# A change to a kernel

A Trainium2 kernel in Tile for eight cores. Each change is traced through the code before it is run; then its result is given, and at the end why.

## The inputs

From the reference program:

~~~python
kernel_name = 'mk_macaron_d1_jaxref_r8_ea59f0'
~~~

The reference program's inputs, by name, type and shape, before any split over the cores:

~~~text
L0_attn_hidden_states: bfloat16 [8, 256, 256]
L0_attn_in_proj_w: bfloat16 [1408, 256]
L0_attn_conv_w: bfloat16 [512, 1, 4]
L0_attn_conv_b: bfloat16 [512]
L0_attn_dt_proj_w: bfloat16 [512, 128]
L0_attn_dt_proj_b: bfloat16 [512]
L0_attn_A_log: bfloat16 [512, 16]
L0_attn_D_param: bfloat16 [512]
L0_attn_out_proj_w: bfloat16 [256, 512]
L0_attn_ln1_w: bfloat16 [256]
L0_attn_ln2_w: bfloat16 [256]
L0_attn_gate_w: bfloat16 [1024, 256]
L0_attn_up_w: bfloat16 [1024, 256]
L0_attn_down_w: bfloat16 [256, 1024]
L0_ffn_gate_w: bfloat16 [256, 32]
L0_ffn_wg: bfloat16 [32, 256, 96]
L0_ffn_wu: bfloat16 [32, 256, 96]
L0_ffn_wd: bfloat16 [32, 96, 256]
L0_ffn_sg: bfloat16 [256, 192]
L0_ffn_su: bfloat16 [256, 192]
L0_ffn_sd: bfloat16 [192, 256]
~~~

## The kernel

This version passes the check below. Parts that the changes do not touch are left out, as marked.

~~~python
from contextlib import ExitStack
from concourse import mybir
import concourse.bass as bass
FP32 = mybir.dt.float32
BF16 = mybir.dt.bfloat16
FP16 = mybir.dt.float16
AF = mybir.ActivationFunctionType
OP = mybir.AluOpType
AX = mybir.AxisListType
D = 256
T = 256
H = 128
NE = 32
FE = 96
NCH = NE * FE // 128
EPS = 1e-5
class Chunk:
    def __init__(self, idx, t0, n):
        self.idx, self.t0, self.n = idx, t0, n
        self.hf, self.p0 = t0 // H, t0 % H
        self.rows = slice(self.p0, self.p0 + n)
        self.ts = slice(t0, t0 + n)
        self.w = n + 2
        self.nil = 2 * H // n
        self.nt = 4 * self.nil
        self.nb = 16 // self.nil
    def tiles(self, t):
        return t[:, :self.nt * self.w].rearrange("p (a b) -> p a b", b=self.w)
def input_shard_spec():
    return {"L0_attn_hidden_states": (("core_a", "core_b", "hbm"), None, None)}
def kernel(tc, ins, outs):
# ... lines 32 to 34 left out
    with ExitStack() as es:
        const = es.enter_context(tc.tile_pool(name="const", bufs=1))
        wts = es.enter_context(tc.tile_pool(name="wts", bufs=1))
        work = es.enter_context(tc.tile_pool(name="work", bufs=2))
        small = es.enter_context(tc.tile_pool(name="small", bufs=2))
        big = es.enter_context(tc.tile_pool(name="big", bufs=1))
        ps = es.enter_context(tc.tile_pool(name="ps", bufs=5, space=bass.MemoryType.PSUM))
        dram = es.enter_context(tc.tile_pool(name="dram", bufs=1, space=bass.MemoryType.DRAM))
        psy = es.enter_context(tc.tile_pool(name="psy", bufs=1, space=bass.MemoryType.PSUM))
        def mm():
            return ps.tile([128, 512], FP32, name="mm", tag="mm")
        es.enter_context(tc.manual_schedule(engines={mybir.EngineType.Activation}))
        xb = const.tile([128, 2, D], BF16, name="xb")
        nc.sync.dma_start(out=xb[:], in_=x_in[0].rearrange("(tt p) d -> p tt d", p=128))
        gate_bf = const.tile([128, 2, NE], BF16, name="gate_bf")
        nc.sync.dma_start(out=gate_bf[:], in_=ins["L0_ffn_gate_w"][:, :].rearrange("(kc k) e -> k kc e", k=128))
        alog = const.tile([128, 4, 16], BF16, name="alog")
        wg_sb = wts.tile([128, 2, NE * FE], BF16, name="wg_sb")
        wu_sb = wts.tile([128, 2, NE * FE], BF16, name="wu_sb")
        wd_sb = wts.tile([128, NCH, D], BF16, name="wd_sb")
        sg_sb = wts.tile([128, 2, 192], BF16, name="sg_sb")
        su_sb = wts.tile([128, 2, 192], BF16, name="su_sb")
        sd_sb = wts.tile([96, 2, D], BF16, name="sd_sb")
        inpT = wts.tile([128, 2, 1408], BF16, name="inpT")
        dwT = wts.tile([128, 8, 256], BF16, name="dwT")
        owT = wts.tile([128, 4, 256], BF16, name="owT")
        dtwT = wts.tile([128, 1, 512], BF16, name="dtwT")
        convw_bc = work.tile([128, 2048], BF16, name="convw_bc", tag="sp", bufs=1)
        ln1 = const.tile([128, 2], BF16, name="ln1")
        ln2 = const.tile([128, 2], BF16, name="ln2")
        convb = const.tile([128, 4], BF16, name="convb")
        dtb = const.tile([128, 4], BF16, name="dtb")
        dpar = const.tile([128, 4], BF16, name="dpar")
        def load_experts(eg):
            for wsb, wkey in ((wg_sb, "L0_ffn_wg"), (wu_sb, "L0_ffn_wu")):
                for kc in range(2):
                    nc.sync.dma_start(
                        out=wsb[:, kc, eg * 768:(eg + 1) * 768].rearrange("k (e f) -> k e f", f=FE),
                        in_=ins[wkey][eg * 8:(eg + 1) * 8, kc * 128:(kc + 1) * 128, :].rearrange("e k f -> k e f"),
                    )
            nc.sync.dma_start(
                out=wd_sb[:, eg * 6:(eg + 1) * 6, :],
                in_=ins["L0_ffn_wd"][eg * 8:(eg + 1) * 8].rearrange("e f d -> (e f) d").rearrange("(c p) d -> p c d", p=128),
            )
# ... lines 79 to 91 left out
        def act_set(name):
            if cur_set[0] != name:
                nc.scalar.preload_act_table_set(name)
                cur_set[0] = name
        LNEXP, SILU, SOFTPLUS = "natural_log_exp_and_others", "silu_and_others", "softplus"
        act_set(LNEXP)
        ones_b = const.tile([128, 1], BF16, name="ones_b")
        nc.vector.memset(ones_b[:], 1.0)
        ident_f = const.tile([128, 128], FP32, name="ident_f")
        nc.gpsimd.affine_select(out=ident_f[:], in_=ones_b[:].to_broadcast([128, 128]), pattern=[[-1, 128]], compare_op=OP.is_equal, fill=0.0, base=0, channel_multiplier=1)
        ident_h = const.tile([128, 128], FP16, name="ident_h")
        nc.vector.tensor_copy(ident_h[:], ident_f[:])
        sel = const.tile([128, NE * FE], BF16, name="sel")
        nc.gpsimd.affine_select(out=sel[:], in_=ones_b[:].to_broadcast([128, 3072]), pattern=[[1, 3072]], compare_op=OP.is_ge, fill=0.0, base=0, channel_multiplier=-FE)
        nc.gpsimd.affine_select(out=sel[:], in_=sel[:], pattern=[[-1, 3072]], compare_op=OP.is_ge, fill=0.0, base=FE - 1, channel_multiplier=FE)
        for dst, key in ((ln1, "L0_attn_ln1_w"), (dtb, "L0_attn_dt_proj_b"), (convb, "L0_attn_conv_b"), (dpar, "L0_attn_D_param"), (ln2, "L0_attn_ln2_w")):
            nc.gpsimd.dma_start(out=dst[:], in_=ins[key][:].rearrange("(kc k) -> k kc", k=128))
        combT = [const.tile([128, H], FP16, name=f"combT{i}") for i in range(5)]
        for c in combT:
            nc.vector.memset(c[:], 0.0)
        a_f = const.tile([128, 4, 16], FP32, name="a_f")
        cw = const.tile([128, 4, 512], BF16, name="cw")
        repsel = const.tile([128, 8, 8, 16], FP16, name="repsel")
        nc.gpsimd.affine_select(out=repsel[:], in_=ones_b[:].unsqueeze(1).unsqueeze(1).to_broadcast([128, 8, 8, 16]), pattern=[[-16, 8], [0, 8], [-1, 16]], compare_op=OP.is_equal, fill=0.0, base=0, channel_multiplier=1)
        sel16 = const.tile([128, 48, 16], BF16, name="sel16")
        nc.gpsimd.affine_select(out=sel16[:], in_=ones_b[:].unsqueeze(1).to_broadcast([128, 48, 16]), pattern=[[-1, 48], [0, 16]], compare_op=OP.is_equal, fill=0.0, base=0, channel_multiplier=1)
        sely = const.tile([128, 16, 128], BF16, name="sely")
        nc.gpsimd.affine_select(out=sely[:], in_=ones_b[:].unsqueeze(1).to_broadcast([128, 16, 128]), pattern=[[128, 16], [-16, 128]], compare_op=OP.is_ge, fill=0.0, base=0, channel_multiplier=1)
        nc.gpsimd.affine_select(out=sely[:], in_=sely[:], pattern=[[-128, 16], [16, 128]], compare_op=OP.is_ge, fill=0.0, base=15, channel_multiplier=-1)
        ddiag = const.tile([128, 4, 128], BF16, name="ddiag")
        nc.gpsimd.affine_select(out=ddiag[:], in_=dpar[:].unsqueeze(2).to_broadcast([128, 4, 128]), pattern=[[0, 4], [-1, 128]], compare_op=OP.is_equal, fill=0.0, base=0, channel_multiplier=1)
        eps_t = const.tile([128, 2], FP32, name="eps_t")
        nc.vector.memset(eps_t[:, 0:1], EPS)
        nc.vector.memset(eps_t[:, 1:2], EPS * EPS)
        nhalf = const.tile([128, 2], FP32, name="nhalf")
        nc.vector.memset(nhalf[:], -0.5)
        tiny = const.tile([128, 1], FP32, name="tiny")
        nc.vector.memset(tiny[:], 1e-20)
        gate_f = const.tile([128, 2, NE], FP32, name="gate_f")
        nc.vector.tensor_copy(gate_f[:], gate_bf[:])
        cvec = {}
        for nm, t_, n in (("ln1", ln1, 2), ("ln2", ln2, 2), ("convb", convb, 4), ("dtb", dtb, 4)):
            f = const.tile([128, n], FP32, name=nm + "f")
            nc.vector.tensor_copy(f[:], t_[:])
            cvec[nm] = f
        CH = [Chunk(0, 0, 128), Chunk(1, 128, 64), Chunk(2, 192, 64)]
        NA, NB, WMAX = 8, 2, 16 * 66
        dA = [big.tile([128, WMAX], FP32, name=f"dA{i}") for i in range(NA)]
        bbuf = [big.tile([128, WMAX], BF16, name=f"bb{i}") for i in range(NB)]
        for t_ in dA + bbuf:
            nc.vector.memset(CH[0].tiles(t_)[:, :, 0:2], 0.0)
        hlast = big.tile([128, 64], FP32, name="hlast")
        def half(hf):
            return slice(hf * H, (hf + 1) * H)
        ALL = slice(0, 128)
        def stats(x, rows=ALL):
            st = small.tile([128, 6], FP32, name="st")
            mv = small.tile([128, 2], FP32, name="mv")
            nc.vector.bn_stats(st[rows], x)
            nc.vector.bn_aggr(mv[rows], st[rows])
            return mv
        def rsqrt(dst, terms, rows=ALL):
            act_set(LNEXP)
            lnv = small.tile([128, 2], FP32, name="lnv")
            for c, (src, scale, e) in enumerate(terms):
                nc.scalar.activation(out=lnv[rows, c:c + 1], in_=src, func=AF.Ln, scale=scale, bias=eps_t[rows, e:e + 1])
            nc.scalar.activation(out=dst, in_=lnv[rows, :len(terms)], func=AF.Exp, scale=-0.5)
        def rsqrt_pool(dst, terms, rows=ALL):
            k = len(terms)
            v = small.tile([128, 2], FP32, name="rv")
            for c, (src, scale, bias) in enumerate(terms):
                nc.gpsimd.tensor_scalar(v[rows, c:c + 1], src, scale, bias, OP.mult, OP.add)
            nc.gpsimd.tensor_tensor(out=dst, in0=v[rows, :k], in1=nhalf[rows, :k], op=OP.pow)
        def moe(x, xo, combT, precise, rows=ALL, npool=0, ahead=1, early=True, plan=None):
            n = rows.stop - rows.start
            nq = 512 // n
            mv = stats(x, rows)
            yield "As"
            rstd = small.tile([128, 1], FP32, name="rstd")
            if precise:
                rsqrt(rstd[rows], [(mv[rows, 1:2], 1.0, 0)], rows)
            else:
                rsqrt_pool(rstd[rows], [(mv[rows, 1:2], 1.0, EPS)], rows)
            yield "A0"
            XD, idn = (FP32, ident_f) if precise else (FP16, ident_h)
            xn = work.tile([128, D], XD, name="xn", tag="xn%d" % precise)
            nc.vector.tensor_scalar(xn[rows], x, mv[rows, 0:1], rstd[rows, 0:1], OP.subtract, OP.mult)
            yield "A"
            xT = work.tile([128, 2, H], FP16, name="xT")
            pt = ps.tile([128, 512 if precise else 1024], XD, name="pt", tag="mm")
            for kc in range(2):
                nc.tensor.transpose(pt[:, kc * n:(kc + 1) * n], xn[rows, kc * 128:(kc + 1) * 128], idn[rows, rows])
            ptv = pt[:, :2 * n].rearrange("p (a b) -> p a b", b=n)
            if precise:
                xTf = work.tile([128, 2, H], FP32, name="xTf", tag="xn1")
                nc.scalar.copy(xTf[:], ptv)
                nc.vector.tensor_copy(xT[:], ptv)
            elif n < H:
                nc.vector.tensor_copy(xT[:, :, :n], ptv)
            else:
                nc.scalar.copy(xT[:, :, :n], ptv)
            yield "B"
            lg = mm()
            for kc in range(2):
                if precise:
                    nc.tensor.matmul(lg[rows, :NE], lhsT=xTf[:, kc, :n], rhs=gate_f[:, kc, :], start=kc == 0, stop=kc == 1)
                else:
                    nc.tensor.matmul(lg[rows, :NE], lhsT=xT[:, kc, :n], rhs=gate_bf[:, kc, :], start=kc == 0, stop=kc == 1)
            sc = small.tile([128, NE + 2], FP32, name="sc")
            nc.vector.memset(sc[rows, NE:], -1.0)
            eg = small.tile([128, NE], FP32, name="eg")
# ... lines 203 to 205 left out
            else:
                act_set(SILU)
                nc.scalar.activation(out=eg[rows], in_=lg[rows, :NE], func=AF.Silu, bias=tiny[rows])
                lgr = small.tile([128, NE], FP32, name="lgr")
                nc.vector.tensor_scalar(lgr[rows], lg[rows, :NE], 1e-20, None, OP.add)
                nc.vector.reciprocal(lgr[rows], lgr[rows])
            yield "C"
            y = psy.tile([128, 512], FP32, name="y", tag="y", bufs=2)
            first = [True]
            SD = FP32 if precise else BF16
            def down(a, j, w, P, last):
                av = a[:P, j * n:(j + 1) * n]
                if n == 128:
                    nc.tensor.matmul(y[:, :D], lhsT=av, rhs=w, start=first[0], stop=last, skip_group_check=True)
                    first[0] = False
                else:
                    for dh in range(2):
                        nc.tensor.matmul(y[:, dh * n:(dh + 1) * n], lhsT=w[:, dh * 128:(dh + 1) * 128], rhs=av, start=first[0], stop=last, skip_group_check=True)
                        first[0] = False
            def gu(P, k, wgs, wus, pool=False):
                gp, up = mm(), mm()
                for dst, ws in ((gp, wgs), (up, wus)):
                    for j in range(k):
                        for kc in range(2):
                            nc.tensor.matmul(dst[:P, j * n:(j + 1) * n], lhsT=ws(j, kc), rhs=xT[:, kc, :n], start=kc == 0, stop=kc == 1)
                c = k * n
                act_set(SILU)
                sgt = work.tile([128, 512], SD, name="sgt", tag="sgt%d" % precise, bufs=3 - precise)
                nc.scalar.activation(out=sgt[:P, :c], in_=gp[:P, :c], func=AF.Silu)
                src = up
                if pool:
                    src = work.tile([128, 512], BF16, name="ups", bufs=2)
                    nc.scalar.copy(src[:P, :c], up[:P, :c])
                return sgt[:P, :c], src[:P, :c]
            pend = []
            def flush(last=False):
                if pend:
                    a2, cs = pend.pop()
                    for j in range(nq):
                        down(a2, j, wd_sb[:, cs[j], :], 128, last and j == nq - 1)
            ns = NCH // nq
            def combine():
                if precise:
                    nc.vector.tensor_scalar(eg[rows], eg[rows], 1.0, None, OP.add)
                    nc.vector.reciprocal(sc[rows, :NE], eg[rows])
                else:
                    nc.vector.tensor_mul(sc[rows, :NE], eg[rows], lgr[rows])
                top = small.tile([128, 8], FP32, name="top")
                mr = small.tile([128, NE + 2], FP32, name="mr")
                nc.vector.max(top[rows], sc[rows])
                nc.vector.memset(top[rows, 6:8], -1.0)
                nc.vector.match_replace(mr[rows], top[rows], sc[rows], 0.0)
                yield "D0"
                cb = small.tile([128, NE], FP32, name="cb")
                nc.vector.tensor_sub(cb[rows], sc[rows, :NE], mr[rows, :NE])
                sm = small.tile([128, 1], FP32, name="sm")
# ... lines 262 to 264 left out
                cbb = small.tile([128, NE], FP16, name="cbb")
                nc.vector.tensor_scalar(cbb[rows], cb[rows], sm[rows, 0:1], None, OP.mult)
                yield "D"
                pcf = ps.tile([128, 1024], FP16, name="pcf", tag="mm")
# ... lines 269 to 272 left out
            def front(st):
                if st == "S":
                    return gu(96, 2, lambda j, kc: sg_sb[:, kc, j * 96:(j + 1) * 96], lambda j, kc: su_sb[:, kc, j * 96:(j + 1) * 96])
                return gu(128, nq, lambda j, kc: wg_sb[:, kc, (st * nq + j) * 128:(st * nq + j + 1) * 128],
                          lambda j, kc: wu_sb[:, kc, (st * nq + j) * 128:(st * nq + j + 1) * 128], st < npool)
            fronts, prods, bps = {}, {}, {}
            def prod(st):
                sgt, up = fronts.pop(st)
                if st == "S":
                    a = prods[st] = work.tile([128, 512], BF16, name="a", tag="a2", bufs=3)
                    nc.vector.tensor_mul(a[:96, :2 * n], sgt, up)
                else:
                    a = prods[st] = work.tile([128, 512], SD, name="a", **({"tag": "ct", "bufs": 3} if rows.start else {"tag": "a%d" % precise, "bufs": 2}))
                    nc.vector.tensor_mul(a[:], sgt, up)
            def weights(st):
                bp = mm()
# ... lines 289 to 291 left out
                if st < npool:
                    cbs = work.tile([128, 512], BF16, name="cbs", bufs=1)
                    nc.scalar.copy(cbs[:], bp[:])
                    a2 = work.tile([128, 512], BF16, name="a2", tag="a2", bufs=3)
                    nc.gpsimd.tensor_mul(a2[:], prods.pop(st)[:], cbs[:])
                    bps[st] = a2
                else:
                    bps[st] = bp
            def apply(st):
                if st == "S":
                    a = prods.pop(st)
                    for j in range(2):
                        down(a, j, sd_sb[:, j, :], 96, False)
                    return
                a2 = src = bps.pop(st)
                if st >= npool:
                    a2 = work.tile([128, 512], BF16, name="a2", tag="a2", bufs=3)
                    nc.vector.tensor_mul(a2[:], prods.pop(st)[:], src[:])
                flush()
                pend.append((a2, [st * nq + j for j in range(nq)]))
            if plan is None:
                steps = list(range(ns))
                steps.insert(ns - 2, "S")
                plan = [f"g{st}" for st in steps[:ahead]]
                plan = plan + ["*"] if early else ["*"] + plan
                for k, st in enumerate(steps):
                    plan += [f"x{st}"] + ([f"b{st}"] if st != "S" else []) + [f"m{st}"]
                    if k + ahead < len(steps):
                        plan.append(f"g{steps[k + ahead]}")
            else:
                plan = plan.split()
            comb = combine()
            for tok in plan:
                if tok == "*":
                    yield from comb
                elif tok in ("D0", "D", "P", "E"):
                    while next(comb) != tok:
                        pass
                    yield tok
                else:
                    st = tok[1:] if tok[1:] == "S" else int(tok[1:])
                    if tok[0] == "g":
                        fronts[st] = front(st)
                    else:
                        {"x": prod, "b": weights, "m": apply}[tok[0]](st)
                    yield tok
# ... lines 338 to 340 left out
            else:
                ys = work.tile([128, 2 * n], FP32, name="ys", tag="xh")
# ... lines 343 to 349 left out
        def run(g, n):
            for _ in range(n):
                next(g, None)
        def to(g, label):
            for got in g:
                if got == label:
                    return
            assert label is None
        x1 = big.tile([128, 2, D], FP32, name="x1")
        h0 = big.tile([128, 2, D], FP32, name="h0")
        xp = big.tile([128, T + 4], FP16, name="xp")
        nc.vector.memset(xp[:, 0:3], 0.0)
        xs = big.tile([128, 4, T], FP16, name="xs")
        zs = big.tile([128, 4, T], FP16, name="zs")
        sp = big.tile([128, 4, T], BF16, name="sp")
        dtx = [big.tile([128, 4 * H], BF16, name=f"dtx{i}") for i in range(2)]
        bb_in = [big.tile([128, H], FP16, name=f"bin{i}") for i in range(2)]
        cc_in = [big.tile([128, 4 * H], FP16, name=f"cin{i}") for i in range(2)]
        dxd = [dram.tile([8, 16, 4, c.n], BF16, name=f"dxd{c.idx}") for c in CH]
        cd = [dram.tile([16, 8, 4, c.n], FP16, name=f"cd{c.idx}") for c in CH]
        bt = [big.tile([128, 8, H], FP16, name=f"bt{i}") for i in range(2)]
        y2 = big.tile([128, 4, T], BF16, name="y2")
        def quads(p, n=4):
            return p[:, :n * H].rearrange("p (a b) -> p a b", b=H)
        def pre(hf):
            ts = half(hf)
            x = x1[:, hf, :]
            mv = stats(x)
            rr = small.tile([128, 2], FP32, name="rr")
            rsqrt_pool(rr[:], [(mv[:, 1:2], 1.0, EPS), (mv[:, 1:2], 1.0 + EPS, EPS * EPS)])
            yield "A1"
            hn = work.tile([128, D], FP32, name="hn", tag="xn1")
# ... lines 382 to 384 left out
            hT = work.tile([128, 2, H], FP16, name="hT")
# ... lines 386 to 394 left out
            def proj(dst, o):
                for kc in range(2):
                    nc.tensor.matmul(dst, lhsT=inpT[:, kc, o:o + 128], rhs=hT[:, kc, :], start=kc == 0, stop=kc == 1)
# ... lines 398 to 401 left out
            dtin = work.tile([128, H], FP16, name="dtin")
# ... lines 403 to 449 left out
        dq, ct, ch_, py_ = {}, {}, {}, {}
        NPE = 3
        def expand(c, b):
            q_ = dq[c.idx, b] = work.tile([128, 8 * H], BF16, name="dq", bufs=3)
            c_ = ct[c.idx, b] = work.tile([128, 4 * H], FP16, name="ct", bufs=3)
            if c.idx == 0 and b < NPE:
                for r in range(2):
                    pq = mm()
                    il = 2 * b + r
                    nc.tensor.matmul(pq[:], lhsT=sel16[:, il * 8:(il + 1) * 8, :].rearrange("p a b -> p (a b)"), rhs=dtx[0][:], start=True, stop=True)
                    nc.scalar.copy(q_[:, r * 512:(r + 1) * 512], pq[:])
                pb = mm()
                nc.tensor.matmul(pb[:], lhsT=repsel[:, b].rearrange("p a b -> p (a b)"), rhs=cc_in[0][:], start=True, stop=True)
                nc.scalar.copy(c_[:], pb[:])
            else:
                k = c.nil
                nc.sync.dma_start(out=q_[:], in_=dxd[c.idx][:, k * b:k * (b + 1)].rearrange("d i g t -> d (i g t)").unsqueeze(1).to_broadcast([8, 16, 8 * H]))
                k //= 2
                nc.sync.dma_start(out=c_[:], in_=cd[c.idx][:, k * b:k * (b + 1)].rearrange("n h g t -> n (h g t)").unsqueeze(0).to_broadcast([8, 16, 4 * H]))
        dcount = [0]
        dA_of = {}
        def decay(c, b):
            t_ = dA_of[c.idx, b] = dA[dcount[0] % NA]
            dcount[0] += 1
            v = c.tiles(t_)
            if c.n < H:
                nc.gpsimd.memset(v[:, :, 0:2], 0.0)
            half_t = c.nt // 2
            for r in range(2):
                pa = mm()
                for q in range(half_t):
                    il, g = c.nil * b + (r * half_t + q) // 4, q % 4
                    nc.tensor.matmul(pa[:, q * c.n:(q + 1) * c.n], lhsT=asel[:, g, il * 8:(il + 1) * 8, :].rearrange("p a b -> p (a b)"), rhs=sp[:, g, c.ts], start=True, stop=True)
                nc.scalar.activation(out=v[:, r * half_t:(r + 1) * half_t, 2:], in_=pa[:].rearrange("p (a b) -> p a b", b=c.n), func=AF.Exp, scale=-1.0)
        bcount = [0]
        bb_of = {}
        def sb(c, b):
            t_ = bb_of[c.idx, b] = bbuf[bcount[0] % NB]
            bcount[0] += 1
            v = c.tiles(t_)
            if c.idx == 1 and b < NB:
                nc.vector.memset(v[:, :, 0:1], 0.0)
            if c.idx > 0:
                nc.vector.tensor_copy(v[:, :, 1:2], hlast[:, b * c.nt:(b + 1) * c.nt].unsqueeze(2))
            k = c.nil
            bv = bt[c.hf][:, :, c.p0:c.p0 + c.n].rearrange("p (g hi) t -> p hi g t", hi=2)[:, b * k // 8].unsqueeze(1).to_broadcast([128, k, 4, c.n])
            nc.vector.tensor_mul(v[:, :, 2:].rearrange("p (a g) t -> p a g t", g=4), dq[c.idx, b][:].rearrange("p (a g t) -> p a g t", g=4, t=c.n), bv)
        def ss(c, b):
            L = c.nt * c.w
            hh = work.tile([128, WMAX], BF16, name="hh")
            nc.vector.tensor_tensor_scan(hh[:, :L], dA_of[c.idx, b][:, :L], bb_of[c.idx, b][:, :L], 0.0, OP.mult, OP.add)
            ch = ch_[c.idx, b] = work.tile([128, 8 * H], BF16, name="ch", bufs=3)
            hv = c.tiles(hh)
            m = 8 * c.n
            for k in range(c.nil // 2):
                eng = nc.vector if c.idx == len(CH) - 1 and b == c.nb - 1 and k == 0 else nc.gpsimd
                eng.tensor_mul(
                    ch[:, k * m:(k + 1) * m].rearrange("p (a g t) -> p a g t", a=2, g=4),
                    hv[:, 8 * k:8 * k + 8, 2:].rearrange("p (a g) t -> p a g t", a=2),
                    ct[c.idx, b][:, k * m // 2:(k + 1) * m // 2].rearrange("p (g t) -> p g t", g=4).unsqueeze(1).to_broadcast([128, 2, 4, c.n]))
            if c.idx < 2:
                nc.gpsimd.tensor_copy(hlast[:, b * c.nt:(b + 1) * c.nt].unsqueeze(2), hv[:, :, c.w - 1:c.w])
        def skip(c):
            py_[c.idx] = psy.tile([128, 512], FP32, name="py", tag="py", bufs=1)
            for g in range(4):
                nc.tensor.matmul(py_[c.idx][:, g * c.n:(g + 1) * c.n], lhsT=ddiag[:, g, :], rhs=xs[:, g, c.ts], start=g == 0, stop=False, skip_group_check=True)
        def sely_mm(c, b, lo=0, hi=None):
            m = 4 * c.n
            for r in range(lo, hi or c.nil):
                nc.tensor.matmul(py_[c.idx][:, :m], lhsT=sely[:, c.nil * b + r, :], rhs=ch_[c.idx, b][:, r * m:(r + 1) * m], start=False, stop=b == c.nb - 1 and r == c.nil - 1, skip_group_check=True)
        def sy(c):
            nc.vector.tensor_mul(y2[:, :, c.ts], py_[c.idx][:, :4 * c.n].rearrange("p (g t) -> p g t", g=4), zs[:, :, c.ts])
        mine_of = {}
        def back(c, npool, plan):
            n, rows, last = c.n, c.rows, c.idx == len(CH) - 1
            pt_ = dict(tag="py", bufs=1) if last else dict(tag="y", bufs=2)
            po = psy.tile([128, 512], FP32, name="po", **pt_)
            for g in range(4):
                nc.tensor.matmul(po[rows, :D], lhsT=y2[:, g, c.ts], rhs=owT[:, g, :], start=g == 0, stop=g == 3)
            h = work.tile([128, D], FP32, name="h")
            nc.vector.tensor_add(h[rows], h0[rows, c.hf, :], po[rows, :D])
            xh = work.tile([128, D], FP32, name="xh", tag="xh")
            (nc.vector if last else nc.gpsimd).tensor_add(xh[rows], x1[rows, c.hf, :], h[rows])
            yield "1"
            sq = work.tile([128, D], BF16, name="sq", tag="hT")
            ssum = small.tile([128, 1], FP32, name="ssum")
            nc.scalar.activation(out=sq[rows], in_=h[rows], func=AF.Square, accum_out=ssum[rows])
            r2 = small.tile([128, 1], FP32, name="r2")
            rsqrt_pool(r2[rows], [(ssum[rows], 1.0 / D, EPS)], rows)
            yield "2"
            h2 = work.tile([128, D], FP16, name="h2")
            (nc.vector.tensor_scalar(h2[rows], h[rows], r2[rows, 0:1], None, OP.mult) if last else
             nc.scalar.activation(out=h2[rows], in_=h[rows], func=AF.Copy, scale=r2[rows, 0:1]))
            h2T = work.tile([128, 2, H], FP16, name="h2T")
            pt = ps.tile([128, 1024], FP16, name="pt", tag="mm")
            for kc in range(2):
                nc.tensor.transpose(pt[:, kc * n:(kc + 1) * n], h2[rows, kc * 128:(kc + 1) * 128], ident_h[rows, rows])
            for kc in range(2):
                if last and kc == 0:
                    nc.vector.tensor_scalar(h2T[:, kc, :n], pt[:, kc * n:(kc + 1) * n], cvec["ln2"][:, kc:kc + 1], None, OP.mult)
                else:
                    nc.scalar.activation(out=h2T[:, kc, :n], in_=pt[:, kc * n:(kc + 1) * n], func=AF.Copy, scale=cvec["ln2"][:, kc:kc + 1])
            yield "3a"
            gs = []
            nq = 512 // n
            for s0 in range(0, 8, nq):
                gp, up = mm(), mm()
                for dst, w in ((gp, gwT), (up, uwT)):
                    for j in range(nq):
                        f = s0 + j
                        for kc in range(2):
                            nc.tensor.matmul(dst[:, j * n:(j + 1) * n], lhsT=w[kc][:, f * 128:(f + 1) * 128], rhs=h2T[:, kc, :n], start=kc == 0, stop=kc == 1)
                sgt = work.tile([128, 512], BF16, name="sgt", tag="sgt0", bufs=3)
                act_set(SILU)
                nc.scalar.activation(out=sgt[:], in_=gp[:], func=AF.Silu)
                gs.append((s0, sgt, up))
                yield "3m"
            yield "3"
            pm = psy.tile([128, 512], FP32, name="pm", **pt_)
            for s0, sgt, up in gs:
                a = work.tile([128, 512], BF16, name="a", tag="a2", bufs=3)
                nc.vector.tensor_mul(a[:], sgt[:], up[:])
                if s0 == 0:
                    yield "4a"
                for j in range(nq):
# ... lines 575 to 578 left out
            x2 = work.tile([128, D], FP32, name="x2", bufs=3)
            nc.vector.tensor_add(x2[rows], xh[rows], pm[rows, :D])
            if c.p0 == 0:
                mine_of[c.hf] = work.tile([128, D], BF16, name="mine")
            mine = mine_of[c.hf]
            yield from moe(x2[rows], mine[rows], combT[2 + c.idx], False, rows, npool, plan=plan)
            if rows.stop < H:
                return
            every = work.tile([128, 8, D], BF16, name="every", tag="sp", bufs=1)
            with tc.collective(replica_groups=[list(range(8))], shared_outs=[every[:]], sems=1) as cc:
                (recv,) = cc.sems
                cc.remote_dma_broadcast_einops(every[:], mine[:], remote_sem=recv, repeat="R p f -> S p R f")
                cc.wait_inc(recv, 16, acquire=[every[:]])
            nc.sync.dma_start(out=out[:, half(c.hf), :].rearrange("r p d -> p r d"), in_=every[:])
        asel = const.tile([128, 4, 128, 16], BF16, name="asel")
        def build_selectors():
            for g in range(4):
                nc.gpsimd.affine_select(
                    out=asel[:, g], in_=a_f[:, g, :].unsqueeze(1).to_broadcast([128, 128, 16]),
                    pattern=[[-1, 128], [0, 16]], compare_op=OP.is_equal, fill=0.0, base=0, channel_multiplier=1)
            for j in range(4):
                nc.gpsimd.affine_select(
                    out=cw[:, j, :].rearrange("p (a r b) -> p a r b", r=4, b=16),
                    in_=convw_bc[:].rearrange("p (a r b j) -> p a r b j", a=8, r=4, j=4)[:, :, :, :, j],
                    pattern=[[-16, 8], [0, 4], [-1, 16]], compare_op=OP.is_equal, fill=0.0, base=0, channel_multiplier=1)
        m0 = moe(xb[:, 0, :], x1[:, 0, :], combT[0], True)
        m1 = moe(xb[:, 1, :], x1[:, 1, :], combT[1], True)
        for step in ("A", "B", "C"):
            to(m0, step)
            to(m1, step)
        nc.scalar.activation(out=a_f[:], in_=alog[:], func=AF.Exp)
        act_set(SILU)
        build_selectors()
        to(m0, "E")
        to(m1, "E")
        to(m0, "m2")
        to(m1, "m0")
        to(m0, "m3")
        to(m1, "m1")
        to(m0, "m4")
        to(m1, "m2")
        to(m0, "F")
        p0, p1 = pre(0), pre(1)
        run(p0, 2)
        to(m1, "m3")
        run(p0, 2)
        to(m1, "m4")
        run(p0, 1)
        to(m1, None)
        run(p0, 4)
        gwT = [work.tile([128, 1024], BF16, name=f"gwT{kc}", tag="sgt1") for kc in range(2)]
        uwT = [work.tile([128, 1024], BF16, name=f"uwT{kc}", tag="a1") for kc in range(2)]
        for dst, key in ((gwT, "L0_attn_gate_w"), (uwT, "L0_attn_up_w")):
            for kc in range(2):
                nc.sync.dma_start_transpose(out=dst[kc][:], in_=ins[key][:, kc * 128:(kc + 1) * 128])
        b0 = back(CH[0], 4, plan="g0 g1 D0 D P E x0 b0 m0 g2 x1 b1 m1 g3 x2 b2 m2 gS x3 b3 m3 g4 xS mS g5 x4 b4 m4 x5 b5 m5")
        b1 = back(CH[1], 0, plan="D0 D P E g0 x0 b0 gS m0 xS mS g1 x1 b1 m1 g2 x2 b2 m2")
        b2 = back(CH[2], 0, plan="g0 gS D g1 P x0 E b0 xS x1 m0 b1 g2 m1 mS x2 b2 m2")
        c0, c1, c2 = CH
        with tc.manual_schedule(engines={mybir.EngineType.DVE, mybir.EngineType.PE}):
            decay(c0, 0)
            expand(c0, 0)
            skip(c0)
            sb(c0, 0)
            run(p1, 1)
            decay(c0, 1)
            expand(c0, 1)
            sb(c0, 1)
            ss(c0, 0)
            run(p1, 1)
            decay(c0, 2)
            expand(c0, 2)
            expand(c0, 3)
            run(p1, 2)
            sb(c0, 2)
            ss(c0, 1)
            decay(c0, 3)
            sely_mm(c0, 0)
            expand(c0, 4)
            decay(c0, 4)
            sb(c0, 3)
            ss(c0, 2)
            decay(c0, 5)
            sely_mm(c0, 1)
            expand(c0, 5)
            decay(c0, 6)
            decay(c0, 7)
            sb(c0, 4)
            ss(c0, 3)
            run(p1, 1)
            sely_mm(c0, 2)
            expand(c0, 6)
            run(p1, 1)
            sb(c0, 5)
            ss(c0, 4)
            sely_mm(c0, 3)
            expand(c0, 7)
            sb(c0, 6)
            ss(c0, 5)
            run(p1, 2)
            sely_mm(c0, 4)
            run(p1, 1)
            decay(c1, 0)
            expand(c1, 0)
            sb(c0, 7)
            ss(c0, 6)
            sely_mm(c0, 5)
            decay(c1, 1)
            decay(c1, 2)
            expand(c1, 1)
            ss(c0, 7)
            sely_mm(c0, 6)
            decay(c1, 3)
            expand(c1, 2)
            sb(c1, 0)
            sb(c1, 1)
            decay(c2, 0)
            ss(c1, 0)
            sely_mm(c0, 7)
            sy(c0)
            decay(c2, 1)
            sb(c1, 2)
            to(b0, "1")
            decay(c2, 2)
            decay(c2, 3)
            act_set(SILU)
            expand(c1, 3)
            ss(c1, 1)
            skip(c1)
            sely_mm(c1, 0)
            expand(c2, 0)
            sb(c1, 3)
            to(b0, "2")
            sely_mm(c1, 1)
            ss(c1, 2)
            to(b0, "3")
            expand(c2, 1)
            ss(c1, 3)
            sely_mm(c1, 2)
            sb(c2, 0)
            to(b0, "4a")
            ss(c2, 0)
            to(b0, "4b")
            expand(c2, 2)
            sb(c2, 1)
            sely_mm(c1, 3)
            to(b0, "4")
            sy(c1)
            to(b0, "As")
            to(b0, "A0")
            ss(c2, 1)
            to(b1, "1")
            expand(c2, 3)
            to(b0, "A")
            to(b1, "2")
            sb(c2, 2)
            to(b0, "B")
            to(b0, "C")
            to(b0, "g0")
            ss(c2, 2)
            to(b1, "3a")
            to(b0, "g1")
            to(b0, "D0")
            to(b0, "D")
            to(b1, "3")
            to(b0, "P")
            to(b0, "E")
            skip(c2)
            sely_mm(c2, 0)
            sb(c2, 3)
            to(b1, "4a")
            to(b0, "x0")
            ss(c2, 3)
            to(b0, "b0")
            to(b1, "4")
            to(b0, "m0")
            sely_mm(c2, 1)
            to(b0, "g2")
            to(b0, "x1")
            to(b1, "As")
            to(b1, "A0")
            to(b0, "b1")
            to(b0, "m1")
            to(b0, "g3")
            to(b1, "A")
            sely_mm(c2, 2)
            sely_mm(c2, 3, 0, 2)
            to(b1, "B")
            to(b0, "x2")
            to(b0, "b2")
            to(b0, "m2")
            sely_mm(c2, 3, 2, 4)
            sy(c2)
            to(b1, "C")
            to(b2, "1")
            to(b2, "2")
            to(b0, "gS")
            to(b1, "D0")
            to(b0, "x3")
            to(b0, "b3")
            to(b2, "3a")
            to(b0, "m3")
            to(b1, "D")
            to(b2, "3")
            to(b0, "g4")
            to(b2, "4a")
            to(b1, "P")
            to(b1, "E")
            to(b2, "4")
            to(b0, "xS")
            to(b0, "mS")
            to(b0, "g5")
            to(b2, "As")
            to(b2, "A0")
            to(b0, "x4")
            to(b0, "b4")
            to(b0, "m4")
            to(b1, "g0")
            to(b1, "x0")
            to(b0, "x5")
            to(b0, "b5")
            to(b2, "A")
            to(b2, "B")
            to(b1, "b0")
            to(b2, "C")
            to(b2, "g0")
            to(b2, "gS")
            to(b2, "D")
            to(b0, "m5")
            to(b1, "gS")
            to(b1, "m0")
            to(b1, "xS")
            to(b2, "g1")
            to(b2, "P")
            to(b2, "x0")
            to(b2, "E")
            to(b0, "F")
            to(b1, "mS")
            to(b2, "b0")
            to(b2, "xS")
            to(b2, "x1")
            to(b2, "m0")
            to(b2, "b1")
            to(b1, "g1")
            to(b2, "g2")
            to(b2, "m1")
            to(b2, "mS")
            to(b2, "x2")
            to(b1, "x1")
            to(b1, "b1")
            to(b1, "m1")
            to(b2, "b2")
            to(b2, "m2")
            to(b1, "g2")
            to(b2, "F")
            to(b1, "x2")
            to(b1, "b2")
            to(b1, "m2")
            to(b1, "F")
            to(b0, None)
            to(b1, None)
            to(b2, None)
~~~

## The check

Each version is built for the chip and then run in the instruction-level simulator with its race detector on. The run must end, and the outputs must be finite and agree with the reference within bounds. A version can fail by a data race, a semaphore race, a deadlock, NaN or inf, wrong values, a read of memory that it has not written, or a refusal by the build. The simulator fills memory that was never written with NaN and refuses most reads of bytes that still belong to an earlier tile. Tile gives a tile its slot at its first write; tiles of one tag take their slots in the order in which the code first writes them, while other ready work may be reordered; a deadlock over slots is found when the kernel is built.

## Change 1, to the kernel above

~~~diff
--- before.py
+++ after.py
@@ -156,6 +156,8 @@
             for c, (src, scale, e) in enumerate(terms):
                 nc.scalar.activation(out=lnv[rows, c:c + 1], in_=src, func=AF.Ln, scale=scale, bias=eps_t[rows, e:e + 1])
             nc.scalar.activation(out=dst, in_=lnv[rows, :len(terms)], func=AF.Exp, scale=-0.5)
+        def bf_tile(late):
+            return work.tile([128, 1024 if late else 512], BF16, name="a2", tag="dq" if late else "a2", bufs=3)
         def rsqrt_pool(dst, terms, rows=ALL):
             k = len(terms)
             v = small.tile([128, 2], FP32, name="rv")
@@ -177,7 +179,7 @@
             xn = work.tile([128, D], XD, name="xn", tag="xn%d" % precise)
             nc.vector.tensor_scalar(xn[rows], x, mv[rows, 0:1], rstd[rows, 0:1], OP.subtract, OP.mult)
             yield "A"
-            xT = work.tile([128, 2, H], FP16, name="xT")
+            xT = work.tile([128, 2, H], FP16, name="xT", tag="hT" if rows.start else "xT")
             pt = ps.tile([128, 512 if precise else 1024], XD, name="pt", tag="mm")
             for kc in range(2):
                 nc.tensor.transpose(pt[:, kc * n:(kc + 1) * n], xn[rows, kc * 128:(kc + 1) * 128], idn[rows, rows])
@@ -210,7 +212,7 @@
                 nc.vector.tensor_scalar(lgr[rows], lg[rows, :NE], 1e-20, None, OP.add)
                 nc.vector.reciprocal(lgr[rows], lgr[rows])
             yield "C"
-            y = psy.tile([128, 512], FP32, name="y", tag="y", bufs=2)
+            y = psy.tile([128, 512], FP32, name="y", **(dict(tag="py", bufs=1) if rows.start else dict(tag="y", bufs=2)))
             first = [True]
             SD = FP32 if precise else BF16
             def down(a, j, w, P, last):
@@ -279,7 +281,7 @@
             def prod(st):
                 sgt, up = fronts.pop(st)
                 if st == "S":
-                    a = prods[st] = work.tile([128, 512], BF16, name="a", tag="a2", bufs=3)
+                    a = prods[st] = bf_tile(rows.start)
                     nc.vector.tensor_mul(a[:96, :2 * n], sgt, up)
                 else:
                     a = prods[st] = work.tile([128, 512], SD, name="a", **({"tag": "ct", "bufs": 3} if rows.start else {"tag": "a%d" % precise, "bufs": 2}))
@@ -292,8 +294,8 @@
                 if st < npool:
                     cbs = work.tile([128, 512], BF16, name="cbs", bufs=1)
                     nc.scalar.copy(cbs[:], bp[:])
-                    a2 = work.tile([128, 512], BF16, name="a2", tag="a2", bufs=3)
-                    nc.gpsimd.tensor_mul(a2[:], prods.pop(st)[:], cbs[:])
+                    a2 = bf_tile(rows.start)
+                    nc.gpsimd.tensor_mul(a2[:, :512], prods.pop(st)[:], cbs[:])
                     bps[st] = a2
                 else:
                     bps[st] = bp
@@ -305,8 +307,8 @@
                     return
                 a2 = src = bps.pop(st)
                 if st >= npool:
-                    a2 = work.tile([128, 512], BF16, name="a2", tag="a2", bufs=3)
-                    nc.vector.tensor_mul(a2[:], prods.pop(st)[:], src[:])
+                    a2 = bf_tile(rows.start)
+                    nc.vector.tensor_mul(a2[:, :512], prods.pop(st)[:], src[:])
                 flush()
                 pend.append((a2, [st * nq + j for j in range(nq)]))
             if plan is None:
@@ -529,13 +531,13 @@
             h = work.tile([128, D], FP32, name="h")
             nc.vector.tensor_add(h[rows], h0[rows, c.hf, :], po[rows, :D])
             xh = work.tile([128, D], FP32, name="xh", tag="xh")
-            (nc.vector if last else nc.gpsimd).tensor_add(xh[rows], x1[rows, c.hf, :], h[rows])
             yield "1"
             sq = work.tile([128, D], BF16, name="sq", tag="hT")
             ssum = small.tile([128, 1], FP32, name="ssum")
             nc.scalar.activation(out=sq[rows], in_=h[rows], func=AF.Square, accum_out=ssum[rows])
             r2 = small.tile([128, 1], FP32, name="r2")
             rsqrt_pool(r2[rows], [(ssum[rows], 1.0 / D, EPS)], rows)
+            (nc.vector if last else nc.gpsimd).tensor_add(xh[rows], x1[rows, c.hf, :], h[rows])
             yield "2"
             h2 = work.tile([128, D], FP16, name="h2")
             (nc.vector.tensor_scalar(h2[rows], h[rows], r2[rows, 0:1], None, OP.mult) if last else
@@ -567,8 +569,8 @@
             yield "3"
             pm = psy.tile([128, 512], FP32, name="pm", **pt_)
             for s0, sgt, up in gs:
-                a = work.tile([128, 512], BF16, name="a", tag="a2", bufs=3)
-                nc.vector.tensor_mul(a[:], sgt[:], up[:])
+                a = bf_tile(rows.start)
+                nc.vector.tensor_mul(a[:, :512], sgt[:], up[:])
                 if s0 == 0:
                     yield "4a"
                 for j in range(nq):
@@ -631,11 +633,11 @@
         for dst, key in ((gwT, "L0_attn_gate_w"), (uwT, "L0_attn_up_w")):
             for kc in range(2):
                 nc.sync.dma_start_transpose(out=dst[kc][:], in_=ins[key][:, kc * 128:(kc + 1) * 128])
-        b0 = back(CH[0], 4, plan="g0 g1 D0 D P E x0 b0 m0 g2 x1 b1 m1 g3 x2 b2 m2 gS x3 b3 m3 g4 xS mS g5 x4 b4 m4 x5 b5 m5")
-        b1 = back(CH[1], 0, plan="D0 D P E g0 x0 b0 gS m0 xS mS g1 x1 b1 m1 g2 x2 b2 m2")
-        b2 = back(CH[2], 0, plan="g0 gS D g1 P x0 E b0 xS x1 m0 b1 g2 m1 mS x2 b2 m2")
+        b0 = back(CH[0], 4, plan="g0 g1 D0 D P x0 E b0 m0 g2 x1 b1 m1 g3 x2 b2 m2 gS x3 b3 m3 xS mS g4 x4 b4 m4 g5 x5 b5 m5")
+        b1 = back(CH[1], 0, plan="D0 D P E g0 x0 b0 m0 gS xS mS g1 x1 b1 m1 g2 x2 b2 m2")
+        b2 = back(CH[2], 0, plan="g0 gS D x0 P xS g1 E b0 m0 x1 b1 m1 g2 mS x2 b2 m2")
         c0, c1, c2 = CH
-        with tc.manual_schedule(engines={mybir.EngineType.DVE, mybir.EngineType.PE}):
+        with tc.manual_schedule(engines={mybir.EngineType.DVE, mybir.EngineType.PE, mybir.EngineType.Pool}):
             decay(c0, 0)
             expand(c0, 0)
             skip(c0)
@@ -693,147 +695,147 @@
             sb(c1, 0)
             sb(c1, 1)
             decay(c2, 0)
+            decay(c2, 1)
             ss(c1, 0)
             sely_mm(c0, 7)
+            decay(c2, 2)
             sy(c0)
-            decay(c2, 1)
-            sb(c1, 2)
-            to(b0, "1")
-            decay(c2, 2)
             decay(c2, 3)
             act_set(SILU)
+            to(b0, "1")
+            sb(c1, 2)
+            to(b0, "2")
             expand(c1, 3)
             ss(c1, 1)
             skip(c1)
             sely_mm(c1, 0)
             expand(c2, 0)
             sb(c1, 3)
-            to(b0, "2")
-            sely_mm(c1, 1)
+            to(b0, "3a")
             ss(c1, 2)
             to(b0, "3")
+            sely_mm(c1, 1)
             expand(c2, 1)
             ss(c1, 3)
+            to(b0, "4a")
             sely_mm(c1, 2)
             sb(c2, 0)
-            to(b0, "4a")
+            to(b0, "4")
             ss(c2, 0)
-            to(b0, "4b")
             expand(c2, 2)
-            sb(c2, 1)
             sely_mm(c1, 3)
-            to(b0, "4")
-            sy(c1)
             to(b0, "As")
             to(b0, "A0")
+            sb(c2, 1)
+            sy(c1)
+            to(b0, "A")
             ss(c2, 1)
-            to(b1, "1")
-            expand(c2, 3)
-            to(b0, "A")
-            to(b1, "2")
-            sb(c2, 2)
             to(b0, "B")
             to(b0, "C")
+            to(b1, "1")
+            to(b1, "2")
             to(b0, "g0")
-            ss(c2, 2)
-            to(b1, "3a")
+            expand(c2, 3)
             to(b0, "g1")
             to(b0, "D0")
             to(b0, "D")
+            sb(c2, 2)
+            to(b0, "P")
+            to(b0, "x0")
+            to(b0, "E")
+            ss(c2, 2)
+            to(b0, "b0")
+            to(b0, "m0")
+            to(b0, "g2")
+            to(b1, "3a")
+            to(b0, "x1")
+            to(b0, "b1")
+            to(b0, "m1")
             to(b1, "3")
-            to(b0, "P")
-            to(b0, "E")
+            sb(c2, 3)
+            ss(c2, 3)
             skip(c2)
             sely_mm(c2, 0)
-            sb(c2, 3)
+            sely_mm(c2, 1)
+            to(b0, "g3")
             to(b1, "4a")
-            to(b0, "x0")
-            ss(c2, 3)
-            to(b0, "b0")
+            to(b0, "x2")
+            to(b0, "b2")
             to(b1, "4")
-            to(b0, "m0")
-            sely_mm(c2, 1)
-            to(b0, "g2")
-            to(b0, "x1")
+            to(b0, "m2")
+            sely_mm(c2, 2)
+            sely_mm(c2, 3, 0, 2)
             to(b1, "As")
             to(b1, "A0")
-            to(b0, "b1")
-            to(b0, "m1")
-            to(b0, "g3")
-            to(b1, "A")
-            sely_mm(c2, 2)
-            sely_mm(c2, 3, 0, 2)
-            to(b1, "B")
-            to(b0, "x2")
-            to(b0, "b2")
-            to(b0, "m2")
+            to(b0, "gS")
+            to(b0, "x3")
+            to(b0, "b3")
             sely_mm(c2, 3, 2, 4)
             sy(c2)
-            to(b1, "C")
             to(b2, "1")
             to(b2, "2")
-            to(b0, "gS")
+            to(b1, "A")
+            to(b1, "B")
+            to(b0, "m3")
+            to(b0, "xS")
+            to(b0, "mS")
+            to(b2, "3a")
+            to(b1, "C")
+            to(b2, "3")
             to(b1, "D0")
-            to(b0, "x3")
-            to(b0, "b3")
-            to(b2, "3a")
-            to(b0, "m3")
             to(b1, "D")
-            to(b2, "3")
             to(b0, "g4")
             to(b2, "4a")
             to(b1, "P")
             to(b1, "E")
             to(b2, "4")
-            to(b0, "xS")
-            to(b0, "mS")
-            to(b0, "g5")
-            to(b2, "As")
-            to(b2, "A0")
             to(b0, "x4")
             to(b0, "b4")
             to(b0, "m4")
+            to(b2, "As")
+            to(b2, "A0")
             to(b1, "g0")
+            to(b0, "g5")
             to(b1, "x0")
             to(b0, "x5")
-            to(b0, "b5")
             to(b2, "A")
             to(b2, "B")
             to(b1, "b0")
+            to(b0, "b5")
             to(b2, "C")
             to(b2, "g0")
             to(b2, "gS")
             to(b2, "D")
+            to(b1, "m0")
             to(b0, "m5")
-            to(b1, "gS")
-            to(b1, "m0")
-            to(b1, "xS")
+            to(b2, "x0")
+            to(b2, "P")
+            to(b2, "xS")
             to(b2, "g1")
-            to(b2, "P")
-            to(b2, "x0")
             to(b2, "E")
             to(b0, "F")
+            to(b1, "gS")
+            to(b1, "xS")
             to(b1, "mS")
             to(b2, "b0")
-            to(b2, "xS")
+            to(b2, "m0")
+            to(b1, "g1")
             to(b2, "x1")
-            to(b2, "m0")
             to(b2, "b1")
-            to(b1, "g1")
-            to(b2, "g2")
             to(b2, "m1")
-            to(b2, "mS")
-            to(b2, "x2")
             to(b1, "x1")
             to(b1, "b1")
             to(b1, "m1")
+            to(b2, "g2")
+            to(b2, "mS")
+            to(b1, "g2")
+            to(b2, "x2")
             to(b2, "b2")
             to(b2, "m2")
-            to(b1, "g2")
-            to(b2, "F")
             to(b1, "x2")
             to(b1, "b2")
             to(b1, "m2")
+            to(b2, "F")
             to(b1, "F")
             to(b0, None)
             to(b1, None)
~~~

### Trace

1. The diff, in order.
 - `bf_tile(late)`: a BF16 tile, `[128, 1024]` under `dq` or `[128, 512]` under `a2`, `bufs=3`.
 - `xT`: tag `hT` when `rows.start` is nonzero.
 - `y`: PSUM tag `py` (1 bank) when `rows.start`, else `y` (2).
 - Both product tiles, `S` and the `a` of `back` go through `bf_tile`; all writes but that of `S` are sliced `[:, :512]`.
 - The `xh` add moves from section "1" to section "2".
 - The three plans are reordered, `Pool` joins the manually scheduled engines, and the driver list is reordered.

2. Who is late? `rows.start` is `t0 % 128`: chunk 0 gives 0, chunk 1 (t0=128) gives 0, chunk 2 (t0=192) gives 64, and `ALL` gives 0. Only `b2` takes the new tags.

3. Shapes. A late tile is 1024×2 = 2048 bytes, exactly the `dq` slot (`8*H` BF16). Could unwritten columns 512–1023 be read? `down` reads `a[:P, j*n:(j+1)*n]`; with n=64, nq=8 the top is 512. For `S` the top is 128, over 96 partitions, both written by `a[:96, :2*n]`. The matmul on the `a` of `back` is partly left out. The `xT` and `hT` slots are both 512 bytes. No pool grows.

4. Does any `to` ask for a label already passed, tripping the assert?
 - `b0`: g0 g1 D0 D P x0 E b0 m0 g2 x1 b1 m1 g3 x2 b2 m2 gS x3 b3 m3 xS mS g4 x4 b4 m4 g5 x5 b5 m5 F, equal to its plan. "4b" is simply run through on the way to "4".
 - `b1`: D0 D P E g0 x0 b0 m0 gS xS mS g1 x1 b1 m1 g2 x2 b2 m2 F, equal.
 - `b2`: g0 gS D x0 P xS g1 E b0 m0 x1 b1 m1 g2 mS x2 b2 m2 F, equal.
 Each `b` token follows its `E`, so `combT` is filled first.

5. `py`, one bank. First writes: py0, py1, py2, po2, pm2, y2. `sy(c0)` precedes `skip(c1)`; `sy(c1)` precedes `skip(c2)`; `sy(c2)` precedes `to(b2, "1")`. po2 is read by the `h` add and pm2 by the `x2` add before "As". y2's first write is the flush at `m1`, because `m0` only appends to `pend`. Every predecessor has been consumed by then. `start=first[0]` clears the bits of that bank alone, and the second `dh` half overwrites columns whose bits are clear, the behaviour the Trainium skill's PSUM page states.

6. Tag `y`, two banks, after the accumulators of `m0` and `m1`: po0, pm0, po1, y0, pm1, y1. At most two are live.

7. Tag `hT`, two slots: the two `hT` tiles of `pre`, sq0, sq1, sq2, then `xT` of `b2`. The `sq` tiles are written by ACT and never read in printed lines, so `xT` finds a slot. For `xh`, the write is now in "2" and its read is the `x2` add after "4". xh0 is read before `b0` "As", ahead of `b1` "2"; xh2 reuses it safely, and `ys` comes later.

8. Recurrence buffers. `bbuf` alternates two: sb(c1,2) follows ss(c1,0); sb(c1,3) follows ss(c1,1); sb(c2,0) follows ss(c1,2); sb(c2,1) follows ss(c1,3); sb(c2,2) follows ss(c2,0); sb(c2,3) follows ss(c2,1). `dA` has eight: `decay(c2, 3)` takes index 7, last scanned by `ss(c0, 7)`, already issued. `hlast` columns for `sb(c2, b)` are written by `ss(c1, b)`, always earlier.

9. `dq`, three slots. After sb(c1,2) none is live; expand(c1,3) 1, expand(c2,0) 2, sb(c1,3) 1, and so on, with at most 2 live until sb(c2,3) empties it. Then `b2`: the `a` of `back` comes and goes; aS 1, m0 makes 2, m1 makes 3 and its flush drops to 2, mS 1, m2 2. Three suffice. `ct` reaches 3 at expand(c2,1), never 4.

10. `ch`, three slots. Is it overrun? Live: c2,0 at `ss(c2, 0)`; c2,1; c2,2 makes three once sely(c1,3) has freed the chunk-1 tiles. Then `ss(c2, 3)` writes a fourth before `sely_mm(c2, 0)` appears in the code. The DVE multiply (the `k == 0` case) must wait for `sely_mm(c2, 0)` on PE.

11. Does that close a cycle? PE's earlier work is the gate/up matmuls of `b1` "3" and then `skip(c2)`. `skip` needs `py`, freed by `sy(c1)`, which is earlier on DVE, plus `ddiag` and `xs`. `sely_mm(c2, 0)` reads ch(c2,0), written by Pool muls already ahead in Pool order. The `b1` matmuls need `mm` slots, counted next. Nothing there needs the stalled DVE multiply or the Pool multiply after it. PE proceeds, frees the slot, and DVE resumes: a stall, not a cycle.

12. `mm`, five banks. Pooled fronts leave nothing live. `b0` "3" leaves two `up`, gone by "4". At `b1` "3" one is live, so step 11 holds. Peak: `b1` b0 leaves a `bp` (1), `b0` b5 another (2), `b2` g0 an `up` (3), `b2` gS adds `gp` and `up` (5). Five fit; ACT's Silu frees `gp`. Then b1 m0, b0 m5 and x0 bring it to 1.

13. Other rings. `sgt0` of 3: `b0` g2, `b1` "3" and `b0` g3 make three, and `b1` 4a then drops one. `a2` of 3: a2_1, `b1`'s `a` and a2_2 make three at `b0` b2; later a2_4, `b1`'s product and a2_5 make three at m5 before its flush. `a0` of 2: `b1` x0 and `b0` x5, both gone after `b1` m0 and m5. `ups` holds at most two.

14. Pool in code order. Could `cbs` (one slot) hang? The ACT copy for `b1` waits on Pool's multiply for `b0`, earlier in both orders. The `decay` memsets wait only on earlier scans. The `hlast` copies wait on scans already issued. New operands are SBUF for Pool (`a2`, `prods`, `cbs`), so no PSUM reaches GpSimd. The two broadcasts stay at the end, in the same sequence; some Pool work in `pre` is left out.

15. Weighing. Values, labels and shapes hold, and every ring fits by count except `ch`. The riskiest new access is the fourth `ch` tile in `ss(c2, 3)`; the line that closes it is `sely_mm(c2, 0)` on PE, which waits on nothing behind that write. What remains is the left-out lines. The version is expected to pass.

Verdict before the run: it passes the check (chance of passing: 82 in 100).

### Result

The version passed the check.

## Why change 1 passed

A near version deadlocked:

~~~text
concourse.bass_interp.DeadlockException: Deadlock detected!
Tile y_2097 (needed by I-2316, InstMatmult from kernel.py::225) is waiting for a slot of tag 'y' (without tag= or offset=, a tile's tag is its name) of pool 'psy' (bufs=2); all of that tag's slots are held by y_1612, y_1877.
If the tiles on a line above must be live at the same time, raise bufs= for their tag or give some of them another tag.
Core 0, ins I-2317, InstMatmult from kernel.py::225 deadlocked waiting for instruction I-2316, InstMatmult from kernel.py::225 to start in instruction I-2317
[cut]
~~~

From that version to this one (the hunks that bear on the fault; 3 others are left out):

~~~diff
--- before.py
+++ after.py
@@ -213,5 +213,5 @@
                 nc.vector.reciprocal(lgr[rows], lgr[rows])
             yield "C"
-            y = psy.tile([128, 512], FP32, name="y", tag="y", bufs=2)
+            y = psy.tile([128, 512], FP32, name="y", **(dict(tag="py", bufs=1) if rows.start else dict(tag="y", bufs=2)))
             first = [True]
             SD = FP32 if precise else BF16
@@ -812,31 +814,27 @@
             to(b2, "g1")
             to(b2, "E")
-            to(b0, "g5")
-            to(b2, "b0")
+            to(b0, "F")
             to(b1, "gS")
             to(b1, "xS")
+            to(b1, "mS")
+            to(b2, "b0")
             to(b2, "m0")
+            to(b1, "g1")
             to(b2, "x1")
             to(b2, "b1")
-            to(b0, "x5")
-            to(b0, "b5")
-            to(b1, "mS")
-            to(b1, "g1")
             to(b2, "m1")
+            to(b1, "x1")
+            to(b1, "b1")
+            to(b1, "m1")
             to(b2, "g2")
             to(b2, "mS")
-            to(b0, "m5")
-            to(b1, "x1")
-            to(b1, "b1")
+            to(b1, "g2")
             to(b2, "x2")
             to(b2, "b2")
             to(b2, "m2")
-            to(b1, "m1")
-            to(b0, "F")
-            to(b1, "g2")
-            to(b2, "F")
             to(b1, "x2")
             to(b1, "b2")
             to(b1, "m2")
+            to(b2, "F")
             to(b1, "F")
             to(b0, None)
~~~

The rule is the code's slot count plus in-order issue under `tc.manual_schedule`, which lists PE: a matmul waiting for a PSUM slot holds every later PE matmul. Tag `y` has two slots.

In the near version the `moe` accumulators of all three chunks used tag `y`. Its list wrote chunk 0's `y` from `b0` "m1", chunk 1's at `to(b1, "mS")`, then chunk 2's at `to(b2, "m1")`, with `to(b0, "m5")` and `to(b0, "F")` still behind. The message says `y_2097` waits while `y_1612` and `y_1877` hold both slots; these are chunks 2, 0 and 1. Counted from the first hunk's header, line 225 is the `dh` matmul of the 64-row branch, and in the list's order chunk 2's first write is the third. The matmuls that would finish chunk 0's sum stand behind `I-2316` on PE, so its slot never frees.

Two things prevent it here. With `rows.start` 64, chunk 2's `y` takes `dict(tag="py", bufs=1)`, whose earlier tenants are read by `sy(c2)`, the `h` add and the `x2` add, all ahead. Also, `to(b0, "F")` now precedes `to(b1, "mS")`, so the `moe` accumulators of chunks 0 and 1, the only two of this phase left on tag `y`, are filled one after the other. The move to `py` alone was not run.

The next tight place is `ch`: `ss(c2, 3)` needs a fourth slot before `sely_mm(c2, 0)`, but nothing ahead of that matmul on PE needs the blocked multiply.

On a chip. No chip run of this version is shown, and a pass in the simulator leaves that open.

The trace in hindsight. Steps 5 and 6 decided it: chunk 2's accumulator starts at `m1` in `py` after every earlier tenant is read, and tag `y` never has more than two live tiles. Recounted: the `mm` peak of 5, the `dq` peak of 3, the `a2` peak of 3 and the fourth `ch` tile of step 10 all hold. The pass settles the stall of steps 10 and 11 as no cycle. Steps 3, 7 and 14 touch lines left out: the matmul on the `a` of `back`, readers of `sq` and the condition of `ys`, and Pool work in `pre`. Their rings raised no complaint in the run.

To carry over. When several interleaved generators keep accumulators in one PSUM tag and PE runs in written order, list each accumulator's first matmul and last read in driver order, and check that no first matmul needing an occupied slot stands ahead of the matmuls that free it.
